# A change to a kernel

A Trainium2 kernel in raw Bass. Each change is traced through the code before it is run; then its result is given, and at the end why.

## The inputs

From the reference program:

~~~python
kernel_name = 'mk_macaron_d1_jaxref_r8_de7a00'
~~~

The reference program's inputs, by name, type and shape:

~~~text
L0_attn_x: float32 [8, 256, 128]
L0_attn_w_q: float32 [128, 128]
L0_attn_w_k: float32 [128, 128]
L0_attn_w_v: float32 [128, 128]
L0_attn_w_o: float32 [128, 128]
L0_ffn_Wg: float32 [128, 8]
L0_ffn_bg: float32 [8]
L0_ffn_W1: float32 [8, 128, 512]
L0_ffn_b1: float32 [8, 512]
L0_ffn_W2: float32 [8, 512, 128]
L0_ffn_b2: float32 [8, 128]
L0_ffn_gamma: float32 [128]
L0_ffn_beta: float32 [128]
~~~

## The kernel

This version passes the check below. Parts that the changes do not touch are left out, as marked.

~~~python
from contextlib import ExitStack
import concourse.bass as bass
import numpy as np
from concourse import mybir
F32 = mybir.dt.float32
F32R = mybir.dt.float32r
U32 = mybir.dt.uint32
ALU = mybir.AluOpType
ACT = mybir.ActivationFunctionType
AX = mybir.AxisListType
P = 128
BATCH, SEQ, D = 8, 256, 128
HEADS, HD = 16, 8
EXPERTS, HID = 8, 512
# ... lines 15 to 19 left out
CH = HID // P
# ... lines 21 to 24 left out
SU = 8
SCALE = HD ** -0.5
M0, M1 = 6, 7
STEPS = 8
MAX_BUF, EXP_BUF = 2, 1
EXP_BANK = 2 * MAX_BUF
PICKS, TABLES, PHASES = 2, 2, 2
PAIRS = TILES // 2
SLOTS = PICKS * TILES + EXPERTS - 1
# ... lines 34 to 39 left out
ROW = D + 1
KEY = 256
ORDERS = 2 * EXPERTS
XB, YB, PB = 8, 4, 4
X_BANK, H_BANK, G_BANK, Y_BANK = 0, 1, 2, 3
# ... lines 45 to 56 left out
CONSTS = dict(bg=EXPERTS, iota8=EXPERTS, iota=SLOTS, round=ORDERS, room=EXPERTS, step=ORDERS, prow=1,
# ... lines 58 to 96 left out
def scattered_of(phase, blocks, s):
    return 16 * len(range(s, phase * SLOTS + blocks, YB))
# ... lines 99 to 106 left out
def build(nc, x, w1, w2, b, consts, rank_mats, ids, fill, watt, rope, sel, out):
    with ExitStack() as ctx:
        def sb(name, shape, dt=F32):
            return ctx.enter_context(nc.sbuf_tensor(name, shape, dt))
        def sem(name):
            return ctx.enter_context(nc.semaphore(name))
        ps = ctx.enter_context(nc.psum_tensor("ps", [P, 8, 512], F32))
        sorted_x = nc.dram_tensor("sorted_x", [SROWS, ROW], F32, kind="Internal").ap()
        expert_y = nc.dram_tensor("expert_y", [PICKS * TOKENS + SROWS, D], F32, kind="Internal").ap()
        x_tok = sb("x_tok", [P, TILES, D])
        w1_hi = sb("w1_hi", [P, EXPERTS, HID], F32R)
        w1_lo = sb("w1_lo", [P, EXPERTS, HID], F32R)
        w2_hl = sb("w2_hl", [P, EXPERTS, CH, 2, D], F32R)
# ... lines 120 to 122 left out
        at, named = 0, {}
# ... lines 124 to 142 left out
        rows1 = sb("rows1", [P, TILES, 1 + ROW])
        rows2 = sb("rows2", [P, 3, 2, ROW])
# ... lines 145 to 184 left out
        count_u, blocks_u = spare[:, 592:608].bitcast(U32), spare[:, 608:624].bitcast(U32)
        b_raw, tri_raw, base_raw = spare[:, 0:HID + D], spare[:, 640:640 + P], spare[:, 768:768 + EXPERTS]
        fold = spare[:, 776:776 + P]
        stage = sb("stage", [P, 2 * EXPERTS * HID])
        ring_hi = sb("ring_hi", [P, 4096], F32R)
        arena = sb("arena", [P, 4864])
        ring_lo = sb("ring_lo", [P, 2048], F32R)
        rot_hi = sb("rot_hi", [P, 2, 2, SEQ], F32R)
# ... lines 193 to 209 stand in the diff
        prob = stage[:, :].rearrange("p (u n) -> p u n", u=TU)
        qk4 = ring_hi[:, :].rearrange("p (s g m n) -> p s g m n", s=2, g=HG, m=2)
        qs4 = ring_lo[:, 0:1024].rearrange("p (g n) -> p g n", g=HG)
        shift = ring_lo[:, 1024:2048]
        shift_v = shift.rearrange("p (t h c) -> p t h c", t=BT, h=HEADS)
        v4 = arena[:, 0:2048].rearrange("p (s t h c) -> p s t h c", s=2, t=BT, h=HEADS)
        t_cos = arena[:, 2048:2560].rearrange("p (m n) -> p m n", m=2)
        t_sin = arena[:, 2560:3072].rearrange("p (m n) -> p m n", m=2)
        rot = arena[:, 3072:3584].rearrange("p (m n) -> p m n", m=2)
# ... lines 219 to 221 left out
        w_loaded = [sem(f"w_loaded{e}") for e in range(EXPERTS)]
# ... lines 223 to 225 left out
        w_folded, b1_steps, b1_moved = sem("w_folded"), sem("b1_steps"), sem("b1_moved")
# ... lines 227 to 240 left out
        x_row_loaded = [sem(f"x_row_loaded{s}") for s in range(XB)]
        y_scattered = [sem(f"y_scattered{s}") for s in range(YB)]
        bx_filled, bx_hi_done, bx_lo_done, picked, h_filled, g_done = (
            sem("bx_filled"), sem("bx_hi_done"), sem("bx_lo_done"), sem("picked"), sem("h_filled"), sem("g_done"))
        gt_filled, gt_hi_done, gt_lo_done, y_filled, y_done = (
            sem("gt_filled"), sem("gt_hi_done"), sem("gt_lo_done"), sem("y_filled"), sem("y_done"))
# ... lines 247 to 252 left out
        att_split, shift_zeroed, ones_set = sem("att_split"), sem("shift_zeroed"), sem("ones_set")
# ... lines 254 to 256 left out
        v_filled, v_ready, sel_filled, qk4_ready = sem("v_filled"), sem("v_ready"), sem("sel_filled"), sem("qk4_ready")
        s_filled, max_done = sem("s_filled"), sem("max_done")
        qs_filled, qs_ready = sem("qs_filled"), sem("qs_ready")
        t_filled, exp_done = sem("t_filled"), sem("exp_done")
# ... lines 261 to 268 left out
        def _(sp):
            row_regs = [sp.alloc_register(f"row{i}") for i in range(4)]
            pad_regs = [sp.alloc_register(f"pad_row{i}") for i in range(EXPERTS)]
            def write_padding():
                sp.wait_ge(sched, SCHED_AT[1] + 1)
                sp.load(pad_regs, pads_at[0:1, 0:EXPERTS])
                for e in range(EXPERTS):
                    row = sp.snap(pad_regs[e], min_val=0, max_val=EXPERTS * ROOM - P)
                    sp.dma_start(sorted_x[bass.ds(row, P), :], fill[e * ROOM:e * ROOM + P, :]).then_inc(padded, 16)
            def refill():
                for e in range(EXPERTS):
                    rows = slice(e * ROOM, (e + 1) * ROOM)
                    sp.dma_start(sorted_x[rows, :], fill[rows, :]).then_inc(refilled, 16)
            def table_ready(k):
                phase, part = k // TABLES, k % TABLES
                sp.wait_ge(sched_ready, k + 1)
                for r in range(EARLY_PAIRS[phase]) if part == 0 else range(EARLY_PAIRS[phase], PAIRS):
                    sp.wait_ge(scattered[r], 16 * 4 * (phase + 1))
            def load_rows(phase, first, last):
                for i in range(first, last):
                    n = phase * SLOTS + i
                    start, many = slot_group(phase, i)
                    if i == start:
                        sp.load(row_regs[0:many], row_of[0:1, i:i + many])
                    if n >= XB:
                        sp.wait_ge(y_scattered[(n - XB) % YB], 16 * ((n - XB) // YB + 1))
                    row = sp.snap(row_regs[i - start], min_val=0, max_val=SROWS - P)
                    sp.dma_start(x_row(n, slice(0, ROW)), sorted_x[bass.ds(row, P), :])\
                        .then_inc(x_row_loaded[n % XB], 16)
            def blocks_scattered(phase, many):
                for s in range(YB):
                    sp.wait_ge(y_scattered[s], scattered_of(phase, many, s))
            def load_y(dst, b):
                for k in range(PICKS):
                    first = k * TOKENS + b * SEQ
                    sp.dma_start(dst[:, k, :, :], expert_y[first:first + SEQ, :].rearrange("(t p) d -> p t d", p=P))\
                        .then_inc(y_loaded[b], 16)
            def store(b):
                sp.wait_ge(x_done, BATCH + b + 1)
                sp.dma_start(out[tiles(b, BT), :, :].rearrange("t p d -> p t d"), x_tok[:, tiles(b, BT), :])\
                    .then_inc(stored, 16)
            for g in range(GROUPS):
# ... lines 311 to 318 stand in the diff
            for part, rows in enumerate((b1_hi, b1_lo)):
                sp.wait_ge(b1_steps, part + 1)
# ... lines 321 to 327 stand in the diff
            sp.dma_start(sel_raw, sel).then_inc(att_loaded, 16)
            sp.dma_start(wa[:, :, :].rearrange("p a m -> p (a m)"), watt).then_inc(att_loaded, 16)
            write_padding()
            load_rows(0, 8, EARLY[0])
            table_ready(1)
            sp.wait_ge(padded, 16 * (1 + EXPERTS))
            load_rows(0, EARLY[0], FIRST_DONE[0] + XB)
            blocks_scattered(0, FIRST_DONE[0])
            load_y(y_got[:, 0, :, :, :], 0)
            load_y(y_got[:, 1, :, :, :], 1)
            load_rows(0, FIRST_DONE[0] + XB, SLOTS)
            blocks_scattered(0, SLOTS)
            for b in range(2, 5):
                sp.wait_ge(x_done, b - 1)
                load_y(y_got[:, b % 2, :, :, :], b)
            refill()
            for b in range(5, BATCH):
                sp.wait_ge(x_done, b - 1)
                load_y(y_got[:, b % 2, :, :, :], b)
            table_ready(2)
            sp.wait_ge(rot_ready, BATCH)
            load_rows(1, 0, EARLY[1])
            table_ready(3)
            load_rows(1, EARLY[1], FIRST_DONE[1] + XB)
# ... lines 352 to 354 left out
            load_rows(1, FIRST_DONE[1] + XB, 36)
            sp.wait_ge(x_done, BATCH + 1)
            load_y(y_got[:, 0, :, :, :], 2)
            load_rows(1, 36, 37)
            sp.wait_ge(x_done, BATCH + 2)
# ... lines 360 to 368 left out
            sp.wait_ge(stored, 16 * BATCH)
        @block.gpsimd
        def _(gp):
# ... lines 372 to 399 left out
            def scatter(q, *ts):
# ... lines 401 to 407 left out
                for t in ts:
                    at = first + t
                    gp.indirect_dma_start(
                        sorted_x, bass.IndirectOffsetOnAxis(ap=place_at[:, u % PLACES, 0, at:at + 1], axis=0),
                        rows1[:, 2 * r + t, 1:1 + ROW], None).then_inc(scattered[r], 16)
# ... lines 413 to 436 left out
            def scatter_y(n):
                gp.wait_ge(y_done, n + 1)
                gp.indirect_dma_start(
                    expert_y, bass.IndirectOffsetOnAxis(ap=x_row(n, slice(D, D + 1)).bitcast(U32), axis=0),
                    y_rows[:, n % YB, :], None).then_inc(y_scattered[n % YB], 16)
# ... lines 442 to 514 left out
            gp.memset(shift.bitcast(F32), 0.0).then_inc(shift_zeroed, 1)
            gp.wait_ge(const_loaded, 32)
            gp.tensor_copy(rows1[:, :, ROW:ROW + 1].bitcast(U32), ids_sb[:, 0, :].unsqueeze(2)).then_inc(ids_set, 1)
# ... lines 518 to 550 left out
        def _(pe):
            expert_regs = [pe.alloc_register(f"pe_expert{i}") for i in range(4)]
            def keep_busy(bank, many):
                for _ in range(many):
                    pe.matmul(ps[:, bank, :], w1_hi[:, 0, 0:P], w1_hi[:, 0, :], start=True, stop=True)
            def ones_busy(bank, many):
                for _ in range(many):
                    pe.matmul(ps[:, bank, :].rearrange("p (c n) -> p c n", c=CH), ones_r[:, :],
                              ones_r[:, :].unsqueeze(1).broadcast_to([P, CH, P]), start=True, stop=True)
# ... lines 560 to 596 left out
                last = (1, 3, FIRST_UNIT + 4, UNITS - 1)[k]
                wide = 2 if k % TABLES == 0 else 1
                bank, col = total_place(k)
                pe.wait_ge(chosen_steps, 2 * last + 2)
                through = sum_before(last) + 1
                pe.matmul(ps[:, bank, col:col + wide * EXPERTS].rearrange("p (s e) -> p s e", s=wide), ones_r[:, :],
                          chosen[:, through + 1 - wide:through + 1, :], start=True, stop=True).then_inc(total_filled, 1)
            def fold_w(e):
                pe.wait_ge(b_loaded, 48)
# ... lines 606 to 612 stand in the diff
                pe.matmul(ps[0:P - 1, e % 4, :], minus_eye_r[0:P - 1, 0:P - 1], w1_hi[0:P - 1, e, :],
                          start=False, stop=True, skip_group_check=True).then_inc(w1_rest, 1)
            def head():
                pe.wait_ge(consts_set, 4)
                ones_busy(Y_BANK, 10)
                transpose_x(0)
                router(0)
                transpose_x(1)
                router(1)
# ... lines 622 to 652 left out
            def turn_rows(n):
                pe.wait_ge(x_row_loaded[n % XB], 16 * (n // XB + 1))
                if n >= 1:
                    pe.wait_ge(bx_lo_done, n)
                pe.transpose(ps[:, X_BANK, 0:P], x_row(n, slice(0, D)), ident).then_inc(bx_filled, 1)
            def up(n, e):
                if n >= 1:
                    pe.wait_ge(g_done, n)
                pe.wait_ge(bx_lo_done, n + 1)
# ... lines 662 to 667 left out
            def turn_g(n):
                s = n % 2
                pe.wait_ge(g_done, n + 1)
                if n == SLOTS + 1:
                    pe.wait_ge(exp_done, EXP_BUF + STEPS * BATCH)
                if g_bank_before(n):
                    pe.wait_ge(gt_lo_done, g_bank_before(n))
                for c in range(CH):
                    mm = pe.transpose(ps[:, g_bank(n), c * P:(c + 1) * P], g_full[:, s, c * P:(c + 1) * P], ident)
                mm.then_inc(gt_filled, 1)
            def down(n, e):
                s = n % 2
                pe.wait_ge(gt_lo_done, n + 1)
                if n >= 1:
                    pe.wait_ge(y_done, n)
                both, one = ps[:, Y_BANK, 0:2 * D], ps[:, Y_BANK, 0:D]
                for c in range(CH):
                    w = w2_hl[:, bass.ds(e, 1), c, :, :].rearrange("p a h n -> p (a h n)")
                    w_hi = w2_hl[:, bass.ds(e, 1), c, 0, :].rearrange("p a n -> p (a n)")
                    if c < CH - 1:
                        pe.matmul(both, bg_hi[:, s, c, :], w, start=(c == 0), stop=False, skip_group_check=True)
                    pe.matmul(one, bg_lo[:, s, c, :], w_hi, start=False, stop=False, skip_group_check=True)
                pe.wait_ge(picked, n + 1)
                pe.matmul(one, pick_r[:, n % PB, :], b_rows[:, :], start=False, stop=False,
                          skip_group_check=True)
                pe.matmul(both, bg_hi[:, s, CH - 1, :], w, start=False, stop=True, skip_group_check=True)\
                    .then_inc(y_filled, 1)
            def blocks(phase):
# ... lines 696 to 706 left out
                for s in range(SLOTS + 2):
# ... lines 708 to 721 left out
                    if phase == 0 and s < 3:
                        keep_busy(Y_BANK, 4)
# ... lines 724 to 733 left out
            def a_transpose_x(b):
                pe.wait_ge(a_ln_done, b + 1)
                for t in range(BT):
                    mm = pe.transpose(ps[:, M1, t * P:(t + 1) * P], xn[:, t, :], ident[:, :])
# ... lines 738 to 743 left out
            def qk(b, p, bank=M1):
                pe.wait_ge(ax_ready, b + 1)
                project(p, 0, bank).then_inc(qk_filled, 1)
            def qk_swapped(b, p, bank=M1):
                pe.wait_ge(cos_done, b + 1)
                project(p, 2, bank).then_inc(qks_filled, 1)
            def values(b, p, bank=M1):
# ... lines 751 to 754 left out
            def place(b, p, g, bank):
                if g == 0:
                    pe.wait_ge(rot_ready, b + 1)
                for m in range(2):
                    o = ps[:, bank, m * SEQ:(m + 1) * SEQ]
                    pe.matmul(o, sel_r[:, 2 * m, g, :], rot_hi[:, p, m, :], start=True, stop=False)
                    mm = pe.matmul(o, sel_r[:, 2 * m + 1, g, :], rot_lo[:, p, m, :], start=False, stop=True)
                mm.then_inc(sel_filled, 1)
            def scores_part(p, u, gg, bank):
                pair, t, jp = u // 4, u // 2 % 2, (u + 1) % 2
                for jj in range(2):
                    r = slice(SLOT * (2 * jp + jj), SLOT * (2 * jp + jj + 1))
                    mm = pe.matmul(ps[:, bank + jj, gg * SEQ:(gg + 1) * SEQ],
                                   qk4[r, p, 2 * pair + gg, 0, t * P:(t + 1) * P],
                                   qk4[r, p, 2 * pair + gg, 1, :], start=True, stop=True)
                return mm
            def scores_t_part(p, v, gg):
                pair, t, jp = v // 4, v // 2 % 2, v % 2
                g = 2 * pair + gg
                for jj in range(2):
                    r = slice(SLOT * (2 * jp + jj), SLOT * (2 * jp + jj + 1))
                    mm = pe.matmul(ps[:, EXP_BANK + 2 * (v % EXP_BUF) + jj, gg * SEQ:(gg + 1) * SEQ],
                                   qk4[r, p, g, 1, t * P:(t + 1) * P], qs4[r, g, :], start=True, stop=True)
                return mm
            def scores_owned(b, u):
                pe.wait_ge(max_done, SU * b + u + 1)
            def scores_free(b, u):
                scores_owned(b, u)
                if u % 4 == 0:
                    pe.wait_ge(qk4_ready, 4 * b + 2 * (u // 4) + 2)
            def first_scores(*us):
# ... lines 786 to 803 stand in the diff
                    keep_busy(2, 3)
                if v % 4 == 0:
                    pe.wait_ge(qs_ready, 2 * b + v // 4 + 1)
                pe.wait_ge(exp_done, STEPS * b + v + 1)
                scores_t_part(p, v, 0)
                if scores_next:
                    scores_part(q, v, 0, 2 * (v % MAX_BUF))
                scores_t_part(p, v, 1).then_inc(t_filled, 1)
                if scores_next:
                    scores_part(q, v, 1, 2 * (v % MAX_BUF)).then_inc(s_filled, 1)
            def place_shifted(b, p, pair, bank=M0):
                pe.wait_ge(max_done, SU * b + 4 * pair + 4 + MAX_BUF)
                for gg in range(2):
                    g = 2 * pair + gg
                    at = gg * SEQ
                    pe.matmul(ps[:, bank, at:at + SEQ], sel_r[:, 0, g, :], rot_hi[:, p, 0, :],
                              start=True, stop=False, skip_group_check=True)
                    pe.matmul(ps[:, bank, at:at + SEQ], sel_r[:, 1, g, :], rot_lo[:, p, 0, :],
                              start=False, stop=False, skip_group_check=True)
                    for t in range(BT):
                        mm = pe.matmul(ps[:, bank, at + t * P:at + (t + 1) * P],
                                       shift[:, t * 512 + g * P:t * 512 + (g + 1) * P], minus_eye_r[:, :],
                                       start=False, stop=(t == BT - 1), skip_group_check=True)
                mm.then_inc(qs_filled, 1)
            def weigh(b, p, pair):
                pe.wait_ge(exp_done, STEPS * b + 4 * pair + 4 + EXP_BUF)
                for gg in range(2):
                    for t in range(BT):
                        for j in range(4):
                            h = 4 * (2 * pair + gg) + j
                            mm = pe.matmul(ps[SLOT * j:SLOT * (j + 1), M0 + pair, gg * SEQ:(gg + 1) * SEQ],
# ... lines 835 to 837 left out
            def turn_y(b, t):
                pe.wait_ge(y4_ready, 2 * b + 2)
                for g in range(HG):
                    mm = pe.transpose(ps[:, M1 - t, g * P:(g + 1) * P], y4[:, g, t * P:(t + 1) * P], ident[:, :])
                mm.then_inc(yq_filled, 1)
            def transpose_y(b, bank=M0):
                pe.wait_ge(y_ready, 2 * b + 2)
                for t in range(BT):
                    mm = pe.transpose(ps[:, bank, t * P:(t + 1) * P], y_tok[:, t, :], ident[:, :])
                mm.then_inc(yt_filled, 1)
            def project_out(b, bank=M0):
                pe.wait_ge(yt_ready, b + 1)
                for t in range(BT):
                    rows = slice(t * P, (t + 1) * P)
                    mm = pe.matmul(ps[:, bank, rows], yt[:, rows], wa[:, 5, :], start=True, stop=True)
# ... lines 853 to 859 stand in the diff
                    weigh(b - 1, q, 1)
                if place_next:
                    place(b + 1, q, 2, M0)
                step(b, p, 1, place_next)
                if last:
                    pe.wait_ge(max_done, MAX_BUF + SU * BATCH)
                    keep_busy(Y_BANK, 2)
                if tail:
                    turn_y(b - 1, 0)
                if place_next:
                    pe.wait_ge(qk4_ready, 4 * b + 7)
                else:
                    pe.wait_ge(y4_ready, 2 * b)
                place_shifted(b, p, 1)
                step(b, p, 2, place_next)
                if last:
                    keep_busy(Y_BANK, 4)
                if tail:
                    pe.wait_ge(qs_ready, 2 * b + 2)
                    turn_y(b - 1, 1)
                if place_next:
                    if tail:
                        scores_owned(b + 1, 3)
                        keep_busy(2 * (3 % MAX_BUF), 2)
                        pe.wait_ge(y_ready, 2 * b - 1)
                    place(b + 1, q, 3, M1)
                step(b, p, 3, place_next)
                if place_next:
                    if b:
                        scores_owned(b + 1, 4)
                        keep_busy(2 * (4 % MAX_BUF), 1)
                    else:
                        pe.wait_ge(exp_done, STEPS * b + 4 + EXP_BUF)
                        keep_busy(EXP_BANK, 3)
                    pe.wait_ge(qk4_ready, 4 * b + 8)
# ... lines 895 to 903 left out
                step(b, p, 4, place_next)
                if last:
                    keep_busy(Y_BANK, 2)
                    router(FIRST_UNIT + b - 2)
                elif b >= 2:
                    scores_owned(b + 1, 5)
                    keep_busy(2 * (5 % MAX_BUF), 2)
# ... lines 911 to 914 left out
                if tail:
                    project_out(b - 1, Y_BANK if last else M0)
                if project_next:
                    qk(b + 2, p)
                step(b, p, 5, place_next)
# ... lines 920 to 925 left out
                if place_next:
                    place_shifted(b + 1, q, 0)
                else:
                    keep_busy(M1, 2)
                step(b, p, 6, place_next)
                if place_next:
                    pe.wait_ge(qs_ready, 2 * b + 3)
# ... lines 933 to 939 left out
                if place_next:
                    values(b + 1, q)
                step(b, p, 7, place_next)
                if b == BATCH - 2:
                    pe.wait_ge(max_done, MAX_BUF + SU * BATCH - 1)
                    totals(2)
                    rank(FIRST_UNIT + 4)
                if project_next:
                    pe.wait_ge(v_ready, b + 2)
                    place(b + 2, p, 0, M1)
                    pe.wait_ge(y4_ready, 2 * b + 1)
                    place(b + 2, p, 1, M0)
            def beside_first(s):
                if s == 28:
                    a_transpose_x(0)
                if s == 29:
                    pe.wait_ge(att_loaded, 32)
                    qk(0, 0, M0)
                if s == 30:
                    qk_swapped(0, 0, M0)
                    a_transpose_x(1)
                if s == 31:
                    pe.wait_ge(sin_done, 1)
                    qk(1, 1, M0)
                if s == 32:
                    qk_swapped(1, 1, M0)
                    pe.wait_ge(att_split, 2)
                    place(0, 0, 0, M1)
                if s == 33:
                    pe.wait_ge(sin_done, 2)
                    place(0, 0, 1, M0)
                    pe.wait_ge(qk4_ready, 1)
                    place(0, 0, 2, M1)
# ... lines 973 to 987 stand in the diff
                if s == 0:
                    weigh(b, 1, 1)
                    pe.wait_ge(y4_ready, 2 * b + 1)
                    rank(u - 2)
                if s == 1:
                    transpose_x(u - 1)
                    turn_y(b, 0)
                    pe.wait_ge(rank_steps, 2 * (u - 2) + 1)
                    turn_y(b, 1)
                if s == 2:
                    router(u - 1)
                    transpose_y(b, M1)
# ... lines 1000 to 1004 left out
            def amid_second(s):
                b = BATCH - 1
                u = FIRST_UNIT + b
                if s == 3:
                    project_out(b, M1)
                if s == 5:
                    pe.wait_ge(gate_steps, GATE_STEPS * (u - 1) + 1)
                    transpose_x(u)
# ... lines 1013 to 1025 stand in the diff
            head()
            blocks(0)
            attention()
            blocks(1)
        @block.scalar
        def _(act):
            def copy_x(u):
                bank, col = turn_place(u)
                wide = unit_tiles(u)[1] * P
                if u >= 1:
                    act.wait_ge(logits_filled, u)
                act.wait_ge(xt_filled, u + 1)
                act.activation(x_t[:, 0:wide], ps[:, bank, col:col + wide], ACT.Copy).then_inc(xt_copied, 1)
            def second_rows(q):
                r = q % PAIRS
                act.wait_ge(ln_done, pair_unit(q)[0] + 1)
                act.wait_ge(ids_set, q + 2)
                act.activation(rows2[:, q % 3, :, 0:D], rows1[:, 2 * r:2 * r + 2, 1:1 + D], ACT.Copy)\
# ... lines 1044 to 1050 stand in the diff
                act.activation(w1_hi[0:P - 1, e, :], ps[0:P - 1, e % 4, :], ACT.Copy).then_inc(w1_hi_done, 1)
            def low_w1(e):
                act.wait_ge(w1_rest, e + 1)
                act.activation(w1_lo[0:P - 1, e, :], ps[0:P - 1, e % 4, :], ACT.Copy).then_inc(w1_split, 1)
            def head():
                copy_x(0)
                second_rows(0)
                second_rows(1)
# ... lines 1059 to 1061 left out
                act.activation(b1_hi, b_raw[0:EXPERTS, 0:HID], ACT.Copy).then_inc(b1_steps, 1)
# ... lines 1063 to 1091 left out
            def rows_high(n):
# ... lines 1093 to 1095 left out
                act.activation(bx_hi, ps[:, X_BANK, 0:P], ACT.Copy).then_inc(bx_hi_done, 1)
# ... lines 1097 to 1105 left out
            def gelu(n):
# ... lines 1107 to 1110 left out
                act.activation(g_full[:, s, :], ps[:, H_BANK, :], ACT.Gelu).then_inc(g_done, 1)
            def g_high(n):
# ... lines 1113 to 1116 left out
                act.activation(bg_hi[:, s, :, :], ps[:, g_bank(n), :].rearrange("p (c n) -> p c n", c=CH), ACT.Copy)\
# ... lines 1118 to 1138 left out
            def a_copy_x(b, p):
                act.wait_ge(a_xt_filled, b + 1)
                act.activation(ax[:, p, :], ps[:, M1, 0:SEQ], ACT.Copy).then_inc(ax_ready, 1)
            def copy_values(b, p, bank=M1):
                act.wait_ge(v_filled, b + 1)
                act.activation(v4[:, p, :, :, 0:HD],
                               ps[:, bank, 0:SEQ].rearrange("p (t h c) -> p t h c", t=BT, h=HEADS),
                               ACT.Copy).then_inc(v_ready, 1)
            def copy_placed(b, p, g, bank):
                act.wait_ge(sel_filled, 4 * b + g + 1)
                act.activation(qk4[:, p, g, :, :], ps[:, bank, :].rearrange("p (m n) -> p m n", m=2),
                               ACT.Identity, bias=shift_row[:, :]).then_inc(qk4_ready, 1)
            def copy_shifted(b, pair, bank=M0):
                act.wait_ge(qs_filled, 2 * b + pair + 1)
                act.activation(qs4[:, 2 * pair:2 * pair + 2, :],
                               ps[:, bank, :].rearrange("p (g n) -> p g n", g=2), ACT.Copy).then_inc(qs_ready, 1)
            def exps(b, v):
                at = EXP_BANK + 2 * (v % EXP_BUF)
                act.wait_ge(t_filled, STEPS * b + v + 1)
                act.activation(prob[:, 2 * v:2 * v + 2, :], ps[:, at:at + 2, :], ACT.Exp, scale=SCALE)\
                    .then_inc(exp_done, 1)
            def copy_weighed(b, pair):
                act.wait_ge(pv_filled, 2 * b + pair + 1)
                act.activation(y4[:, 2 * pair:2 * pair + 2, :],
                               ps[:, M0 + pair, :].rearrange("p (g n) -> p g n", g=2), ACT.Copy).then_inc(y4_ready, 1)
            def copy_y(b, bank=M0):
                act.wait_ge(yt_filled, b + 1)
                act.activation(yt[:, :], ps[:, bank, 0:SEQ], ACT.Copy).then_inc(yt_ready, 1)
            def batch(b, p, tail=True, place_next=True, project_next=True):
# ... lines 1168 to 1171 left out
                if place_next:
                    copy_placed(b + 1, q, 2, M0)
# ... lines 1174 to 1176 left out
                if place_next:
                    copy_placed(b + 1, q, 3, M1)
                exps(b, 3)
                if b >= 2:
                    copy_x(FIRST_UNIT + b - 2)
                if project_next:
                    a_copy_x(b + 2, p)
                if tail:
                    copy_y(b - 1)
                if b >= 2:
                    second_rows(PAIRS + b - 2)
                exps(b, 4)
# ... lines 1189 to 1194 stand in the diff
                    copy_values(b + 1, q)
                else:
                    rows_high(SLOTS)
                    pick(SLOTS)
                exps(b, 7)
                if not place_next:
                    act.activation(act_pad[:, :], neg_half[:, 0:1], ACT.Gelu)
                if project_next:
                    copy_placed(b + 2, p, 0, M1)
                    copy_placed(b + 2, p, 1, M0)
            def split_sel(half):
                act.wait_ge(att_loaded, 32)
                act.activation(sel_r[:, 2 * half:2 * half + 2, :, :].rearrange("p a g m -> p (a g m)"),
                               sel_raw[:, 1024 * half:1024 * half + 1024], ACT.Copy).then_inc(att_split, 1)
            def beside_first(s):
# ... lines 1210 to 1220 left out
                if s == 30:
                    a_copy_x(1, 1)
                if s == 32:
                    copy_placed(0, 0, 0, M1)
                if s == 33:
                    copy_placed(0, 0, 1, M0)
                    copy_placed(0, 0, 2, M1)
                if s == 34:
                    copy_placed(0, 0, 3, M0)
# ... lines 1230 to 1236 stand in the diff
                u = FIRST_UNIT + b
                if s == 0:
                    copy_weighed(b, 1)
                if s == 1:
                    copy_x(u - 1)
                    second_rows(2 * PAIRS - 2)
                if s == 2:
                    copy_y(b, M1)
                if s == 5:
# ... lines 1246 to 1255 stand in the diff
            act.dma_start(ids_sb[:, :, :], ids).then_inc(const_loaded, 16)
            act.dma_start(spare[:, HID + D:HID + D + P + EXPERTS + P], rank_mats).then_inc(b_loaded, 16)
            act.dma_start(b_raw[0:EXPERTS, :], b).then_inc(b_loaded, 16)
            act.dma_start(b_raw[SLOT:SLOT + EXPERTS, :], b).then_inc(b_loaded, 16)
            act.wait_ge(consts_set, 3)
            act.activation(rden[:, :], neg_half[:, :], ACT.Gelu)
            act.wait_ge(const_loaded, 32)
            head()
# ... lines 1264 to 1268 left out
        def _(vec):
# ... lines 1270 to 1367 left out
            def rank_blocks(k):
# ... lines 1369 to 1405 left out
                vec.tensor_tensor(jump[:, :], jump[:, :], named["step"], ALU.add).then_inc(sched, at.up())
# ... lines 1407 to 1462 left out
                                      ALU.add).then_inc(sched, at.up())
                assert before + at.n == SCHED_STEPS[k], (k, at.n)
            def shares(phase):
                vec.wait_ge(e2_ready, phase + 1)
                vec.tensor_scalar(share[:, 1, :], e2[:, :], 1.0, None, ALU.add).then_inc(share_steps, 1)
                vec.wait_ge(share_steps, 3 * phase + 1)
                vec.reciprocal(share[:, 0, :], share[:, 1, :]).then_inc(share_steps, 1)
                vec.wait_ge(share_steps, 3 * phase + 2)
# ... lines 1471 to 1477 stand in the diff
                vec.wait_ge(consts_set, CONSTS_SET)
                vec.tensor_copy(b_rows[hi, :], b_raw[hi, own]).then_inc(b_steps, 1)
                vec.tensor_copy(b_rows[lo, :], b_raw[lo, own]).then_inc(b_steps, 1)
                vec.wait_ge(b1_steps, 1)
                vec.tensor_tensor(b1_lo, b_raw[hi, 0:HID], b1_hi.bitcast(F32), ALU.subtract).then_inc(b1_steps, 1)
                vec.wait_ge(b_steps, 2)
                vec.tensor_tensor(b_rows[lo, :], b_raw[lo, own], b_rows[lo, :].bitcast(F32), ALU.subtract)\
                    .then_inc(b_steps, 1)
            def head():
# ... lines 1487 to 1522 left out
            def rows_low(n):
                vec.wait_ge(bx_hi_done, n + 1)
                vec.tensor_tensor(bx_lo, ps[:, X_BANK, 0:P], bx_hi.bitcast(F32), ALU.subtract)\
                    .then_inc(bx_lo_done, 1)
            def g_low(n):
                s = n % 2
                vec.wait_ge(gt_hi_done, n + 1)
                vec.tensor_tensor(bg_lo[:, s, :, :].rearrange("p c n -> p (c n)"), ps[:, g_bank(n), :],
                                  bg_hi[:, s, :, :].rearrange("p c n -> p (c n)").bitcast(F32), ALU.subtract)\
                    .then_inc(gt_lo_done, 1)
            def y_out(n):
                vec.wait_ge(y_filled, n + 1)
                if n >= YB:
                    vec.wait_ge(y_scattered[n % YB], 16 * (n // YB))
                vec.tensor_reduce(y_rows[:, n % YB, :], ps[:, Y_BANK, 0:2 * D].rearrange("p (h d) -> p d h", h=2),
                                  AX.X, ALU.add)\
                    .then_inc(y_done, 1)
# ... lines 1540 to 1608 left out
            def rotate_cos(b, bank=M1):
# ... lines 1610 to 1612 left out
            def rotate_sin(b, p, bank=M1):
                vec.wait_ge(qks_filled, b + 1)
                vec.tensor_tensor(t_sin, ps[:, bank, :].rearrange("p (m n) -> p m n", m=2),
                                  rope_sb[:, 1:2, :].broadcast_to([P, 2, SEQ]), ALU.mult).then_inc(sin_done, 1)
                vec.wait_ge(sin_done, b + 1)
                if not (isinstance(b, int) and b == 0):
                    vec.wait_ge(rot_ready, b)
                vec.tensor_tensor(rot, t_cos, t_sin, ALU.add).then_inc(rot_sum, 1)
                vec.wait_ge(rot_sum, b + 1)
                vec.tensor_copy(rot_hi[:, p, :, :], rot).then_inc(rot_hi_done, 1)
# ... lines 1623 to 1629 stand in the diff
                        ps[:, at:at + 2, :].rearrange("p j (g n) -> p j g n", g=2),
                        AX.X, ALU.max).then_inc(max_done, 1)
            def divide(b, t):
                vec.wait_ge(yq_filled, 2 * b + t + 1)
                heads = ps[:, M1 - t, :].rearrange("p (h c) -> p h c", h=HEADS)
                if t == 1 or not (isinstance(b, int) and b == 0):
                    vec.wait_ge(y_ready, 2 * b + t)
                vec.reciprocal(rden[:, :], heads[:, :, HD]).then_inc(rden_ready, 1)
                vec.wait_ge(rden_ready, 2 * b + t + 1)
# ... lines 1639 to 1641 left out
            def add_attention(b, bank=M0):
# ... lines 1643 to 1645 left out
            def batch(b, p, tail=True, place_next=True, project_next=True, norm=True):
                if place_next:
# ... lines 1648 to 1652 left out
                if place_next:
# ... lines 1654 to 1660 left out
                if place_next:
# ... lines 1662 to 1666 left out
                if not place_next:
                    list_blocks(2)
                if place_next:
                    maxima(b + 1, 3)
                if b >= 3 and place_next:
                    vec.wait_ge(yt_ready, b)
                    placing(FIRST_UNIT + b - 3)
                if place_next:
                    maxima(b + 1, 4)
                if tail:
                    add_attention(b - 1, M0 if place_next else Y_BANK)
# ... lines 1678 to 1684 left out
                if place_next:
# ... lines 1686 to 1688 left out
                if place_next:
# ... lines 1690 to 1695 left out
                if place_next:
# ... lines 1697 to 1706 left out
            def beside_first(s):
# ... lines 1708 to 1725 left out
                if s == 29:
                    rotate_cos(0, M0)
                    a_norm(1, stats_part=False)
                if s == 30:
                    rotate_sin(0, 0, M0)
                if s == 31:
                    rotate_cos(1, M0)
                if s == 32:
                    rotate_sin(1, 1, M0)
                if s == 34:
                    vec.wait_ge(shift_zeroed, 1)
                if 34 <= s < 34 + SU:
                    maxima(0, s - 34)
            def beside_second(s):
# ... lines 1740 to 1750 left out
                if s == 3:
                    add_attention(b, M1)
# ... lines 1753 to 1774 left out
            def attention():
                maxima(0, SU - 1)
                for b in range(BATCH):
                    batch(b, b % 2, b > 0, b + 1 < BATCH, b + 2 < BATCH, b + 3 < BATCH)
            vec.sem_inc(max_done, MAX_BUF)
# ... lines 1780 to 1794 left out
def shape_constants():
# ... lines 1796 to 1812 left out
    fill = np.zeros((SROWS, ROW), np.uint32)
# ... lines 1814 to 1820 left out
def fixed_columns():
# ... lines 1822 to 1824 left out
    after = np.append(first[1:], KEY * (EXPERTS - 1) + EXPERTS * (TILES + 1))
# ... lines 1826 to 1830 left out
    return dict(iota8=eight, iota=i, round=rounding, room=eight * ROOM, step=(after - first).astype(np.float32), prow=prow, eye=np.eye(P, dtype=np.float32), ones_at=ones_at)
def kernel(L0_attn_x, L0_attn_w_q, L0_attn_w_k, L0_attn_w_v, L0_attn_w_o, L0_ffn_Wg, L0_ffn_bg, L0_ffn_W1,
# ... lines 1833 to 1837 left out
    w1, w2 = np.asarray(L0_ffn_W1), np.asarray(L0_ffn_W2)
    columns = dict(fixed_columns(), bg=L0_ffn_bg, gamma=L0_ffn_gamma, beta=L0_ffn_beta, wg=L0_ffn_Wg)
    arrays = dict(
        x=np.asarray(L0_attn_x).reshape(TILES, P, D),
        w1=w1.transpose(1, 0, 2),
        w2=w2.reshape(EXPERTS, CH, P, D).transpose(2, 0, 1, 3).reshape(P, EXPERTS, HID),
# ... lines 1844 to 1857 left out
~~~

## The check

Each version is built for the chip and then run in the instruction-level simulator with its race detector on. The run must end, and the outputs must be finite and agree with the reference within bounds. A version can fail by a data race, a semaphore race, a deadlock, NaN or inf, wrong values, a read of memory that it has not written, or a refusal by the build. The simulator fills memory that was never written with NaN and refuses most reads of bytes that still belong to an earlier tile. The race detector takes semaphore waits and drains, with what follows from them, as order. Queue order serves between TensorE's matmuls and transposes, except in the row-tile case below; on another engine it does not order a compute instruction's write after an earlier compute instruction's read, whatever the distance. It also counts as data races, when nothing orders them, two engines on one PSUM bank and 32-partition quadrant, reads included; two matmuls from different row tiles of one tiling mode into one bank and quadrant; and two Pool instructions in which different Q7 cores both read or both write the same 16 partitions, the cores being counted from each operand's start partition. A wait on an engine's compute instruction covers its earlier compute instructions. Most reads of SBUF or PSUM bytes last written under another tensor's name are refused, padding included.

## Change 1, to the kernel above

~~~diff
--- before.py
+++ after.py
@@ -193,17 +193,20 @@
         rot_lo = sb("rot_lo", [P, 2, 2, SEQ], F32R)
         ax = sb("ax", [P, 2, SEQ])
         yt = sb("yt", [P, SEQ])
-        w_raw = stage[:, :].rearrange("p (a e n) -> p a e n", a=2, e=EXPERTS)
-        x_rows = stage[:, 0:XB * ROW].rearrange("p (s n) -> p s n", s=XB)
-        y_rows = stage[:, 1056:1568].rearrange("p (s n) -> p s n", s=YB)
+        x_rows = stage[:, 6648:6648 + XB * ROW].rearrange("p (s n) -> p s n", s=XB)
+        y_rows = stage[:, 7680:8192].rearrange("p (s n) -> p s n", s=YB)
         g_full = stage[:, 1568:2592].rearrange("p (s n) -> p s n", s=2)
         sel_raw = stage[:, 4096:6144]
         y_end = stage[:, 4096:6144].rearrange("p (b k t d) -> p b k t d", b=BATCH // 2, k=PICKS, t=BT)
         bx = sb("bx", [P, 2, P], F32R)
         bx_hi, bx_lo = bx[:, 0, :], bx[:, 1, :]
-        bg_hi = ring_hi[:, 2048:3072].rearrange("p (s c n) -> p s c n", s=2, c=CH)
+        bg_hi = sb("bg_hi", [P, 2, CH, P], F32R)
         bg_lo = ring_hi[:, 3072:4096].rearrange("p (s c n) -> p s c n", s=2, c=CH)
         x_rows2 = arena[:, 2048:2048 + XB * ROW].rearrange("p (s n) -> p s n", s=XB)
+        def w1_raw(e):
+            return stage[:, 8192 - HID * (e + 1):8192 - HID * e]
+        def w2_raw(e):
+            return stage[:, HID * e:HID * (e + 1)]
         def x_row(n, cols):
             return (x_rows if n < SLOTS else x_rows2)[:, n % XB, cols]
         b1_hi, b1_lo = ring_lo[0:EXPERTS, 0:HID], ring_lo[0:EXPERTS, HID:2 * HID]
@@ -311,8 +314,8 @@
                 sp.dma_start(x_tok[:, g * GT:(g + 1) * GT, :],
                              x[g * GT:(g + 1) * GT, :, :].rearrange("t p d -> p t d")).then_inc(x_loaded[g], 16)
             for e in range(EXPERTS):
-                sp.dma_start(w_raw[:, 0, e, :], w1[:, e, :]).then_inc(w_loaded[e], 16)
-                sp.dma_start(w_raw[:, 1, e, :], w2[:, e, :]).then_inc(w_loaded[e], 16)
+                sp.dma_start(w1_raw(e), w1[:, e, :]).then_inc(w_loaded[e], 16)
+                sp.dma_start(w2_raw(e), w2[:, e, :]).then_inc(w_loaded[e], 16)
             sp.dma_start(rope_sb[:, :, :], rope).then_inc(rope_loaded, 16)
             dead = slice(EXPERTS * ROOM, SROWS)
             sp.dma_start(sorted_x[dead, :], fill[dead, :]).then_inc(padded, 16)
@@ -321,7 +324,7 @@
                 for e in range(EXPERTS):
                     sp.dma_start((w1_hi, w1_lo)[part][P - 1:P, e, :].bitcast(F32),
                                  rows[e:e + 1, :].bitcast(F32)).then_inc(b1_moved, 16)
-            sp.wait_ge(w_folded, 3)
+            sp.wait_ge(w_folded, 4)
             table_ready(0)
             load_rows(0, 0, 8)
             sp.wait_ge(w_split, EXPERTS)
@@ -606,7 +609,7 @@
                 pe.wait_ge(w_loaded[e], 32)
                 if e >= 4:
                     pe.wait_ge(w1_split, e - 3)
-                pe.matmul(ps[:, e % 4, :], fold, w_raw[:, 0, e, :], start=True, stop=False, skip_group_check=True)\
+                pe.matmul(ps[:, e % 4, :], fold, w1_raw(e), start=True, stop=False, skip_group_check=True)\
                     .then_inc(w_folded, 1)
             def rest_w(e):
                 pe.wait_ge(w1_hi_done, e + 1)
@@ -786,18 +789,33 @@
                 for u in us:
                     if u == 0:
                         pe.wait_ge(gt_lo_done, ONE_G)
-                    pe.wait_ge(max_done, MAX_BUF + u)
+                    if u < 6:
+                        pe.wait_ge(max_done, MAX_BUF + u)
+                    if u == 6:
+                        pe.wait_ge(bx_lo_done, SLOTS)
+                        pe.wait_ge(g_done, SLOTS)
+                    if u == 7:
+                        pe.wait_ge(gt_lo_done, SLOTS)
+                        pe.wait_ge(y_done, SLOTS)
                     if u % 4 == 0:
                         pe.wait_ge(qk4_ready, 2 * (u // 4) + 2)
-                    scores_part(0, u, 0, EXP_BANK)
-                    scores_part(0, u, 1, EXP_BANK).then_inc(s_filled, 1)
+                    bank = EXP_BANK if u < 6 else 2 * (u % MAX_BUF)
+                    scores_part(0, u, 0, bank)
+                    scores_part(0, u, 1, bank).then_inc(s_filled, 1)
+            def first_step():
+                pe.wait_ge(max_done, MAX_BUF + 6)
+                pe.wait_ge(qs_ready, 1)
+                scores_t_part(0, 0, 0)
+                scores_t_part(0, 0, 1).then_inc(t_filled, 1)
+                first_scores(7)
+                scores_free(1, 0)
+                scores_part(1, 0, 0, 0)
+                scores_part(1, 0, 1, 0).then_inc(s_filled, 1)
             def step(b, p, v, scores_next):
                 q = 1 - p
-                if b == 0 and v == 0:
-                    pe.wait_ge(max_done, MAX_BUF + SU)
                 if v == 0:
                     pe.wait_ge(exp_done, STEPS * b + v + 1)
-                    keep_busy(EXP_BANK, 2 if b == 0 else 3)
+                    keep_busy(EXP_BANK, 3)
                 if scores_next:
                     scores_free(b + 1, v)
                 if b == 0 and v == 1:
@@ -853,7 +871,8 @@
                 mm.then_inc(o_filled, 1)
             def batch(b, p, tail=True, place_next=True, project_next=True):
                 q, last = 1 - p, not place_next
-                step(b, p, 0, place_next)
+                if b:
+                    step(b, p, 0, place_next)
                 if last:
                     pe.wait_ge(v_ready, BATCH)
                 if tail:
@@ -973,15 +992,22 @@
                 if s == 34:
                     pe.wait_ge(qk4_ready, 2)
                     place(0, 0, 3, M0)
-                if 34 <= s < 34 + SU:
+                if 34 <= s < 40:
                     first_scores(s - 34)
                 if s == 36:
                     pe.wait_ge(ones_set, 1)
                     pe.wait_ge(qk4_ready, 4)
                     values(0, 0, M0)
+                if s == 37:
+                    place(1, 1, 0, M1)
+                if s == 38:
+                    pe.wait_ge(v_ready, 1)
+                    place(1, 1, 1, M0)
+                    pe.wait_ge(shift_zeroed, 1)
+                    pe.wait_ge(qk4_ready, 5)
+                    place_shifted(0, 0, 0, M1)
                 if s == 39:
-                    pe.wait_ge(shift_zeroed, 1)
-                    place_shifted(0, 0, 0, M1)
+                    first_scores(6)
             def beside_second(s):
                 b = BATCH - 1
                 u = FIRST_UNIT + b
@@ -1013,13 +1039,7 @@
                 if s == 6:
                     router(u)
             def attention():
-                pe.wait_ge(y_done, SLOTS)
-                keep_busy(X_BANK, 5)
-                first_scores(SU - 1)
-                pe.wait_ge(qs_ready, 1)
-                place(1, 1, 0, M1)
-                pe.wait_ge(v_ready, 1)
-                place(1, 1, 1, M0)
+                first_step()
                 for b in range(BATCH):
                     batch(b, b % 2, b > 0, b + 1 < BATCH, b + 2 < BATCH)
             pe.wait_ge(const_loaded, 32)
@@ -1044,7 +1064,7 @@
                     .then_inc(rows2_done, 1)
             def high_w2(e):
                 act.wait_ge(w_loaded[e], 32)
-                act.activation(w2_hl[:, e, :, 0, :], w_raw[:, 1, e, :].rearrange("p (c n) -> p c n", c=CH), ACT.Copy)\
+                act.activation(w2_hl[:, e, :, 0, :], w2_raw(e).rearrange("p (c n) -> p c n", c=CH), ACT.Copy)\
                     .then_inc(w2_hi_done, 1)
             def high_w1(e):
                 act.wait_ge(w_folded, e + 1)
@@ -1189,6 +1209,9 @@
                 exps(b, 5)
                 if place_next:
                     copy_shifted(b + 1, 0)
+                if b == 0:
+                    for s in range(YB):
+                        act.wait_ge(y_scattered[s], scattered_of(0, SLOTS, s))
                 exps(b, 6)
                 copy_weighed(b, 0)
                 if place_next:
@@ -1230,7 +1253,10 @@
                 if s == 36:
                     act.wait_ge(ones_set, 1)
                     copy_values(0, 0, M0)
-                if s == 39:
+                if s == 37:
+                    copy_placed(1, 1, 0, M1)
+                if s == 38:
+                    copy_placed(1, 1, 1, M0)
                     copy_shifted(0, 0, M1)
             def beside_second(s):
                 b = BATCH - 1
@@ -1246,10 +1272,6 @@
                     copy_x(u)
                     second_rows(2 * PAIRS - 1)
             def attention():
-                copy_placed(1, 1, 0, M1)
-                copy_placed(1, 1, 1, M0)
-                for s in range(YB):
-                    act.wait_ge(y_scattered[s], scattered_of(0, SLOTS, s))
                 for b in range(BATCH):
                     batch(b, b % 2, b > 0, b + 1 < BATCH, b + 2 < BATCH)
             act.dma_start(const[:, :], consts).then_inc(const_loaded, 16)
@@ -1471,7 +1493,7 @@
                 vec.tensor_tensor(share[:, 1, :], e2[:, :], share[:, 0, :], ALU.mult).then_inc(share_steps, 1)
             def low_w2(e):
                 vec.wait_ge(w2_hi_done, e + 1)
-                vec.tensor_tensor(w2_hl[:, e, :, 1, :], w_raw[:, 1, e, :].rearrange("p (c n) -> p c n", c=CH),
+                vec.tensor_tensor(w2_hl[:, e, :, 1, :], w2_raw(e).rearrange("p (c n) -> p c n", c=CH),
                                   w2_hl[:, e, :, 0, :].bitcast(F32), ALU.subtract).then_inc(w_split, 1)
             def split_b():
                 hi, lo, own = slice(0, EXPERTS), slice(SLOT, SLOT + EXPERTS), slice(HID, HID + D)
@@ -1623,7 +1645,7 @@
             def maxima(b, *us):
                 for u in us:
                     pair, t, jp = u // 4, u // 2 % 2, (u + 1) % 2
-                    at = 2 * (u % MAX_BUF) if b else EXP_BANK
+                    at = 2 * (u % MAX_BUF) if b or u >= 6 else EXP_BANK
                     vec.wait_ge(s_filled, SU * b + u + 1)
                     vec.tensor_reduce(
                         shift_v[:, t, :, 24].rearrange("p (r g j) -> p r j g", r=2, g=2)[:, pair, 2 * jp:2 * jp + 2, :],
~~~

### Trace

1. The diff, hunk by hunk.
 a. Views: `w_raw` goes; `w1_raw(e)` is stage[8192-512(e+1) : 8192-512e] and `w2_raw(e)` is stage[512e : 512(e+1)]. `x_rows` moves to 6648..7680, `y_rows` to 7680..8192, and `bg_hi` leaves ring_hi for its own F32R tensor.
 b. The SP loads use the new views; SP waits `w_folded` 4 instead of 3.
 c. `fold_w` reads `w1_raw(e)`.
 d. PE `first_scores`: u=6 goes to banks 0,1 and u=7 to banks 2,3, with new waits; `first_step` is new; `step` loses its `max_done` wait.
 e. PE `batch` skips step 0 at b=0.
 f. PE `beside_first`: place(1,1,0), place(1,1,1) and place_shifted(0,0,0) come at s=37/38, and first_scores(6) at s=39.
 g. PE `attention` shrinks to `first_step()` and the batches.
 h. ACT: `high_w2` uses the view; the `y_scattered` waits move before exps(0,6); the copies move to s=37/38.
 i. Vector: `low_w2` uses the view; `maxima` picks banks 0..3 for u>=6.

2. Does x_rows land on weights still being folded? With XB*ROW = 8*129 = 1032, x_rows is 6648..7680. w1_raw(0)=7680..8192, (1)=7168..7680, (2)=6656..7168, (3)=6144..6656. So x_rows touches e=1,2 and eight columns of e=3. `sp.wait_ge(w_folded, 4)` covers folds 0..3, the only printed readers of w1_raw, and each fold waited `w_loaded[e]` 32, which is both DMAs of that e. y_rows is exactly w1_raw(0), and y_out(0) follows a loaded row, hence the same wait.

3. g_full is 1568..2592, formerly over w1 e=3..5 and now over w2_raw(3) (1536..2048), (4) and (5) (up to 3072). Readers are ACT `high_w2` and Vector `low_w2`; the writer is ACT gelu(0). gelu's own waits are left out. `up` has `pe.wait_ge(bx_lo_done, n + 1)`, and bx_lo_done 1 is Vector's rows_low(0). A wait on an engine's compute instruction covers its earlier compute instructions, so every low_w2 issued before rows_low(0) is finished, and each of those waited `w2_hi_done`. The chain closes if low_w2 sits in Vector's head(), whose body (1487 to 1522) is left out. low_w2 is defined among the helpers of that head. Nothing printed places it later.

4. sel_raw 4096..6144 was w2 e=0..3 and is now w1_raw(7)..w1_raw(4). SP waits `w_split` 8 before the DMA, which counts low_w2, not folds. Is fold_w(7) covered? low_w2(7) waits high_w2(7) on ACT, and high_w1(7) waits w_folded 8. If ACT issues high_w1(7) before high_w2(7), w_split 8 implies fold 7. That interleaving is in lines 1063 to 1091, left out, so this is the least certain point of the relocation. No printed line shows a violation.

5. prob against the moved rows. exps(0,v) writes stage 1024v..1024v+1023. v=0 covers 0..1023, now free of x_rows. v=1 and v=2 cover g_full, whose last reader turn_g(38) precedes first_step's matmuls on PE, and exps waits `t_filled` from them. v=4,5 cover sel_raw: PE waited `att_split` 2 at s=32, so t_filled carries those ACT reads. v=6 (6144..7167) is the first over x_rows and v=7 covers y_rows. Before exps(0,6), ACT waits every `y_scattered[s]` at `scattered_of(0, SLOTS, s)`; with SLOTS=39 and YB=4 these are 160,160,160,144. Those completions cover the scatter's reads of y_rows and of x_row column D. PE's own reads of x_rows are earlier than t_filled. The delayed wait is placed early enough.

6. Phase 1: y_rows now lies on prob v=7, read by weigh(7,1,1) on PE at s=0. y_out(39) waits `y_filled` 40, from down(39). Whether down follows beside_second within s is not printed, but down(39) needs gt_lo_done 40 from the later stages of the loop, and `range(SLOTS + 2)` gives two trailing iterations, so it falls at about s=2. x_rows2 is in arena and y_end stops at 6144, so neither meets y_rows.

7. bg_hi: [P,2,4,128] F32R, 4096 bytes per partition more. The whole allocation cannot be summed because lines 120 to 184 are partly left out. Its writer is ACT's `g_high`; its readers are g_low and `down`, all under the new tensor. Freed ring_hi 2048..3072 is qk4[1,0] and qk4[1,1] (512 each); bg_lo 3072..4096 is qk4[1,2], qk4[1,3]. So copy_placed(1,1,0) and (1,1,1) during the blocks touch no bg_lo. copy_placed(1,1,2), in batch 0, waits sel_filled 7, issued after down(38). No overlap remains.

8. Banks M0=6 and M1=7 at s=36..38. s=36 waits qk4_ready 4, so all of (0,0,*) is copied out; values go to bank 6. s=37: place(1,1,0) into bank 7, rot_ready 2 awaited inside, rotate_sin(1,1) was at s=32. s=38: v_ready 1 frees bank 6 for place(1,1,1); qk4_ready 5 frees bank 7; place_shifted waits max_done 0+0+4+2=6, that is maxima 0..3, Vector's s=34..37, with PE scores 0..3 issued by s=37. ACT takes copy_placed(1,1,0), then (1,1,1), then copy_shifted, PE's order. No cycle. place(1,1,2,M0) in batch 0 needs bank 6 free: `scores_free(1, 0)` waits qk4_ready 4+0+2=6, kept in first_step.

9. Scores. `max_done` starts at 2. u=0..5 at s=34..39 wait 2..7 and use banks 4,5. u=6 at s=39 uses banks 0,1: bx_lo_done 39 means rows_low(38) has read bank 0 (after ACT's rows_high), and g_done 39 means gelu(38) has read bank 1. No later up or turn_rows of phase 0 exists once those hold. Could PE block itself at s=39, with up(38) behind this wait? The loop order (708 to 733) is left out; three pipeline stages in SLOTS+2 iterations make up(38) due at s=38, or at s=39 ahead of the extra work. Not shown as a cycle.
 u=7 uses banks 2,3: gt_lo_done 39 covers G and y_done 39 covers Y. On PE the first needs turn_g(38) and the second down(38), both already issued before attention().

10. Vector: maxima(0,5) at s=39, maxima(0,6) at s=40 with `at`=0, maxima(0,7) in attention with `at`=2. PE writes match: 2*(6%2)=0, 2*(7%2)=2. s_filled counts run 1..8 in u order, then 9 for (1,0). Row tiles: u=6 uses slots 2,3, one per bank, after earlier full-row writers were awaited through their readers.

11. first_step: max_done 8 means maxima 0..5 done, so banks 4,5 are free; qs_ready 1 from s=38; the skipped exp_done 1 is satisfied by the initial EXP_BUF credit and guarded no earlier exp. scores_free(1,0) waits max_done 9, maxima(0,6) done, so banks 0,1 are free. step(0,0,1) then waits max_done 10 before `keep_busy(2, 3)`: maxima(0,7) is done, banks 2,3 free. ACT's exps(0,0) gets t_filled 1 before PE waits for maxima 6 or 7. No loop closes.

12. Weighing: every printed chain closes. The riskiest new access is first_scores(6) into banks 0,1 while phase 0 still drains, closed by `pe.wait_ge(bx_lo_done, SLOTS)` and `pe.wait_ge(g_done, SLOTS)`. Residual doubt ranks as the sel_raw DMA against folds 4..7 (a race), then the position of up(38) (a hang), then the 4 KiB of bg_hi. The forecast is a pass.

Verdict before the run: it passes the check (chance of passing: 73 in 100).

### Result

The version passed the check.

## Why change 1 passed

A near version failed with a data race:

~~~text
RaceCondition: Single-core race (core 0)
WRITE(stage) without proper synchronization with prior op READ(stage) that updates y_scattered2 to 144, but this WRITE only waited on y_scattered2 >= 128.
Prior Instruction I-1238 :  PL DMACopy out=[dt.float32@expert_y_set:[[128, 22400], [1, 128]]] in=[dt.float32@stage_set+7936:[[8192, 128], [1, 128]], dt.uint32@stage_set+386:[[8192, 128], [1, 1]], R[Pool_last_index_1236]] queue=qPoolDynamic mode=Copy oob_is_err=True cce_op=AluOpType.bypass single_packet=False ant_dge_precooked=False  update:S[y_scattered2]+=16
[cut]
~~~

From that version to this one (the hunks that bear on the fault; 6 others are left out):

~~~diff
--- before.py
+++ after.py
@@ -194,6 +194,5 @@
         ax = sb("ax", [P, 2, SEQ])
         yt = sb("yt", [P, SEQ])
-        w_raw = stage[:, :].rearrange("p (a e n) -> p a e n", a=2, e=EXPERTS)
-        x_rows = stage[:, 0:XB * ROW].rearrange("p (s n) -> p s n", s=XB)
+        x_rows = stage[:, 6648:6648 + XB * ROW].rearrange("p (s n) -> p s n", s=XB)
         y_rows = stage[:, 7680:8192].rearrange("p (s n) -> p s n", s=YB)
         g_full = stage[:, 1568:2592].rearrange("p (s n) -> p s n", s=2)
@@ -1207,4 +1210,7 @@
                 if place_next:
                     copy_shifted(b + 1, 0)
+                if b == 0:
+                    for s in range(YB):
+                        act.wait_ge(y_scattered[s], scattered_of(0, SLOTS, s))
                 exps(b, 6)
                 copy_weighed(b, 0)
@@ -1214,7 +1220,4 @@
                     rows_high(SLOTS)
                     pick(SLOTS)
-                if b == 0:
-                    for s in range(YB):
-                        act.wait_ge(y_scattered[s], scattered_of(0, SLOTS, s))
                 exps(b, 7)
                 if not place_next:
~~~

The likeliest break was the stretch of `stage` that the softmax shares with the block rows. `exps(0, v)` writes 1024 columns of `prob`, starting at column 1024v, while Pool's `scatter_y` still reads `y_rows` and column D of `x_row`. ACT's `y_scattered` waits now come late, just before `exps(0, 6)`. That is sound because `x_rows` starts at 6648, so `exps(0, 6)` (6144 to 7167) is its first overwriter. The waits ask for 160, 160, 160 and 144.

The near version kept `x_rows` at column 0 and put these waits before `exps(0, 7)`. Its message names a read at stage+386 = 2·129+128, row slot 2, and at 7936, `y_rows` slot 2. An increment to 144 is the ninth, block 34. The writer is not named; it is likely `exps(0, 0)`, over 0 to 1023. `first_step` releases it through `t_filled` before `first_scores(7)` waits for `y_done`. The value 128 fits `y_out(34)`, or the load of row 38. The earlier passing kernel also had `x_rows` at 0, but waited in ACT's `attention()` before any batch.

The deciding rule comes from the message and the DMA page of the Trainium skill: a DMA's data is settled at its semaphore's full count, and a lower value of that semaphore does not show it.

The trace in hindsight. Step 5 decided it: columns 0 to 1023 are "now free of x_rows", and the `y_scattered` waits precede v=6. 

Steps 3, 4, 6 and 9 rested partly on left-out lines: the order of the weight splits, and where `down` and `up` fall in the loop. Step 11 also took the initial `exp_done` credit from unprinted code. The pass settles the `sel_raw` race and the hang at `up(38)` in the simulator, and the space for `bg_hi`; on a chip these are not run. Step 12 named the bank reuse by `first_scores(6)` as the riskiest access, whereas the near run shows the `stage` reuse to be at least as tight.

To carry over. When a wait for DMA completions is moved later past writes into a shared buffer, list the columns each earlier write covers, and check that no source still being read by those DMAs lies under them.
